# A change to a kernel

A Trainium2 kernel in raw Bass for eight cores. Each change is traced through the code before it is run; then its result is given, and at the end why.

## The inputs

From the reference program:

~~~python
kernel_name = 'mk_lm_tower_d2_tok_ids2048_r4_9e42ef'
~~~

The reference program's inputs, by name, type and shape, before any split over the cores:

~~~text
x: int32 [4, 512]
L0_tok_ts_w: float32 [129]
L0_tok_pos_w: float32 [1023]
L0_attn_wq_a: float32 [384, 512]
L0_attn_q_norm_w: float32 [384]
L0_attn_wq_b: float32 [3072, 384]
L0_attn_wkv_a: float32 [192, 512]
L0_attn_kv_norm_w: float32 [128]
L0_attn_wkv_b: float32 [4096, 128]
L0_attn_wo: float32 [512, 2048]
L0_ffn_w_gate_up: float32 [2816, 512]
L0_ffn_w_down: float32 [512, 1408]
L1_attn_wq: float32 [512, 512]
L1_attn_wk: float32 [512, 256]
L1_attn_wv: float32 [512, 256]
L1_attn_wo: float32 [512, 512]
L1_ffn_c_fc: float32 [512, 2048]
L1_ffn_c_proj: float32 [512, 2048]
~~~

## The kernel

This version passes the check below. Parts that the changes do not touch are left out, as marked.

~~~python
from contextlib import ExitStack
import numpy as np
import concourse.bass as bass
from concourse import mybir
F32 = mybir.dt.float32
F32R = mybir.dt.float32r
BF16 = mybir.dt.bfloat16
I32 = mybir.dt.int32
ALU = mybir.AluOpType
ACT = mybir.ActivationFunctionType
AX = mybir.AxisListType.X
P = 128
NCORES = 8
S = 512
D = 512
TT = S // P
NT = TT
KT = D // P
QT = TT // 2
NH = 16
LORA = 128
QLORA = 384
QK = QLORA // P
ROPE = 64
QKV0 = QLORA + LORA + ROPE
SCALE0 = float(LORA + ROPE) ** -0.5
INTER = 1408
# ... lines 28 to 30 left out
PAIRS, HALVES, HALF = NH // 2, NH, S // 2
FF = 2048
HD = 32
# ... lines 34 to 40 left out
C_ROPEQ, C_ALL = C_N, C_N + 2 * S
def constants(half):
    c = np.zeros((P, C_ALL), np.float32)
    r = np.arange(P)
    c[:, C_ID:C_ID + P] = np.eye(P)
    c[:, C_MASK:C_MASK + P] = np.where(r[None, :] <= r[:, None], 0.0, -1e30)
    pos = np.arange(S, dtype=np.float32)
    inv = (1.0 / 10000.0 ** (np.arange(0, ROPE, 2, dtype=np.float32) / ROPE)).astype(np.float32)
# ... lines 49 to 55 stand in the diff
    ang = (pos[:, None] * inv[None, :]).astype(np.float32)
    cos, sin = np.cos(ang), np.sin(ang)
    t = np.concatenate([np.repeat(cos, 2, 1), np.stack([-sin, sin], -1).reshape(S, HD)], 1)
    t = t.reshape(TT, P, 2 * HD)
    c[:, C_RK1:C_RK1 + TT * 2 * HD] = t.transpose(1, 0, 2).reshape(P, -1)
    t = t[QT * half:QT * (half + 1)] * SCALE1
    c[:, C_RQ1:C_RQ1 + QT * 2 * HD] = t.transpose(1, 0, 2).reshape(P, -1)
# ... lines 63 to 65 left out
def small_rows(ts_w, q_norm_w, kv_norm_w, following):
    c = np.zeros((P, S_N), np.float32)
    r = np.arange(P)
    c[:, S_TS:S_TS + PASSES] = np.repeat(ts_w[:BUCKETS].reshape(PASSES, BPP).T, P // BPP, axis=0)
    c[:, S_QN:S_QN + QK] = q_norm_w.reshape(QK, P).T
    c[:, S_KV] = kv_norm_w
    c[:, S_GRP] = r // 32
    c[:, S_ID32:S_ID32 + 32] = (r[:, None] % 32 == np.arange(32)[None, :])
    c[:, S_EXT:S_EXT + NT * 4] = np.concatenate([following.reshape(NT * 4, 32).T] * 4, 0).view(np.float32)
    return c
def tower_kernel(nc, a, out):
    ctx = ExitStack()
    with ctx:
        def sb(name, shape, dt=F32, c=ctx, side="left"):
            return c.enter_context(nc.sbuf_tensor(name, shape, dt, side=side))
        def sem(name, c=ctx):
            return c.enter_context(nc.semaphore(name))
# ... lines 83 to 88 left out
        PS = ctx.enter_context(nc.psum_tensor("PS", [P, 8, 512], F32))
        H = sb("H", [P, NT, D])
        CST = sb("CST", [P, C_N])
        IDB = sb("IDB", [P, P], BF16)
        MASKB = sb("MASKB", [P, P], BF16)
        STAT = sb("STAT", [P, TT, 6])
        MV = sb("MV", [P, TT, 2])
        NHALF = sb("NHALF", [P, 2 * TT])
# ... lines 97 to 100 left out
        ident = CST[:, C_ID:C_ID + P]
        SML = sb("SML", [P, S_N])
        TSC, QNW, KVW = SML[:, S_TS:S_TS + PASSES], SML[:, S_QN:S_QN + QK], SML[:, S_KV:S_KV + 1]
# ... lines 104 to 112 left out
        def barrier(eng, clears=False):
# ... lines 114 to 134 left out
        WQN = sb("WQN", [P, W0_AHEAD, QLORA], F32, arena_l, "right")
# ... lines 136 to 141 left out
        OPS = sb("OPS", [P, NOP, S], F32R, arena_h)
# ... lines 143 to 148 left out
        TRIG = sb("TRIG", [P, 2, S], F32, arena_h)
        PARTS = 2
        SPAN = 4 * S // PARTS
        with ExitStack() as ar:
            XB = sb("XB", [P, S], I32, ar)
            EXTF = sb("EXTF", [P, NT * 4], F32, ar)
            BITS = sb("BITS", [P, 2, 4 * S], I32, ar)
            EXB = sb("EXB", [P, 2, 4 * S], BF16, ar)
            MSK = sb("MSK", [P, PASSES, 4 * S], BF16, ar)
            POSW = sb("POSW", [P, S + D - P], F32, ar)
            TSH = sb("TSH", [P, 3, PASSES], BF16, ar)
            TSF = sb("TSF", [P, 3, PASSES], F32, ar)
            TSR = sb("TSR", [P, 2, PASSES], F32, ar)
# ... lines 162 to 164 left out
            SQ = sb("SQ", [P, 2, QLORA + LORA], F32, ar)
# ... lines 166 to 168 left out
            KR = sb("KR", [P, 2, 2, ROPE], F32, ar)
            QL = sb("QL", [P, 2, QLORA], F32, ar)
            CN = sb("CN", [P, 2, LORA], F32, ar)
            KP = sb("KP", [P, 2, 2 * ROPE], F32, ar)
# ... lines 173 to 196 left out
        def part(t, u, x):
# ... lines 198 to 213 left out
        def rope_weights(eng, p):
            eng.dma_start(WR[:, p % 2, :, :], a["wpe"][p].rearrange("(k p) c -> p k c", p=P)).then_inc(wr_loaded[p % 2], 16)
# ... lines 216 to 233 left out
        def e_sync(eng):
# ... lines 235 to 237 left out
            eng.dma_start(POSW[:, :], bass.AP(a["pos_w"].tensor, 0, [[1, P], [1, S + D - P]])).then_inc(s_pos, 16)
# ... lines 239 to 255 left out
        def e_pool(eng):
            eng.memset(NHALF[:, :], -0.5).then_inc(s_pre, 1)
            eng.memset(ONES[:, :], 1.0).then_inc(s_pre, 1)
            def value_low(n):
                eng.wait_ge(hi_ready, HIS * (n + 1))
                f = OPS[:, :, n * P:(n + 1) * P]
                eng.tensor_tensor(f[:, VLO, :], CN[:, n % 2, :], f[:, VH, :].bitcast(F32), ALU.subtract).then_inc(vlo_ready, 1)
# ... lines 263 to 265 left out
            def rms(n):
                eng.wait_ge(ssq_ready, 2 * n + 2)
                eng.tensor_scalar(MSQ[:, n, :], SSQ[:, n, :], 1e-6, 1.0, ALU.add, ALU.mult).then_inc(msq_ready, 1)
# ... lines 269 to 286 left out
        def e_act(eng):
            def exponent(n):
                if n >= 2:
                    eng.wait_ge(mask_ready, (n - 1) * PASSES)
                for x in range(PARTS):
                    eng.wait_ge(expo_ready, PARTS * n + x + 1)
                    eng.activation(part(EXB, n % 2, x), part(BITS, n % 2, x), ACT.Relu, bias=-127.0).then_inc(exb_ready, 1)
            def weights(*heads):
                for h in heads:
# ... lines 296 to 299 left out
                    eng.activation(flat(WQKE[:, u, :, :]), PS[:, QK_BANK, 0:QLORA], ACT.Copy).then_inc(wqk_sb, 1)
                    eng.wait_ge(wvo_ps, h + 1)
                    eng.activation(head_out_weights(h), PS[:, VO_BANK, :], ACT.Copy, scale=KVW).then_inc(wvo_sb, 1)
            def xnt(n):
# ... lines 304 to 306 left out
                eng.activation(flat(XNT[:, n % 2, :, :]), PS[:, XT_BANK0, :], ACT.Copy).then_inc(xt_ready, 1)
# ... lines 308 to 313 left out
            def latents(n):
# ... lines 315 to 318 left out
                eng.activation(CN[:, n % 2, :], RAW_C, ACT.Copy, scale=RMS[:, n, 0:1]).then_inc(latent_ready, 1)
                eng.activation(QL[:, n % 2, :], RAW_Q, ACT.Copy, scale=RMS[:, n, 1:2]).then_inc(latent_ready, 1)
            def high(n):
                f = OPS[:, :, n * P:(n + 1) * P]
                eng.wait_ge(kt_ps, n + 1)
                eng.activation(f[:, KH, :], KP_TURNED, ACT.Copy).then_inc(hi_ready, 1)
# ... lines 325 to 327 left out
                eng.activation(f[:, CH_, :], C_TURNED, ACT.Copy, scale=KVW).then_inc(hi_ready, 1)
                eng.activation(f[:, VH, :], CN[:, n % 2, :], ACT.Copy).then_inc(hi_ready, 1)
            eng.dma_start(XB[:, :], a["x"].to_broadcast([P, S])).then_inc(s_ids, 16)
# ... lines 331 to 365 left out
        def e_dve(eng):
            def table_parts():
                k = 0
                for part in range(3):
                    src = TSC if part == 0 else TSR[:, part - 1, :]
                    eng.tensor_copy(TSH[:, part, :], src).then_inc(s_tab, 1)
                    eng.wait_ge(s_tab, k + 1)
                    eng.tensor_copy(TSF[:, part, :], TSH[:, part, :]).then_inc(s_tab, 1)
                    eng.wait_ge(s_tab, k + 2)
                    k += 2
                    if part < 2:
                        eng.tensor_tensor(TSR[:, part, :], src, TSF[:, part, :], ALU.subtract).then_inc(s_tab, 1)
                        k += 1
                        eng.wait_ge(s_tab, k)
                for part in range(3):
                    eng.tensor_tensor(TAB[:, part, :, :], ID32.unsqueeze(1).to_broadcast([P, PASSES, 32]),
                                      TSF[:, part, :].unsqueeze(2).to_broadcast([P, PASSES, 32]), ALU.mult).then_inc(s_tab, 1)
            def expo(n):
                if n >= 2:
                    eng.wait_ge(exb_ready, PARTS * (n - 1))
                for r in range(4):
                    eng.tensor_scalar(BITS[:, n % 2, r * S:(r + 1) * S].bitcast(F32), XB[:, :], EXTF[:, 4 * n + r:4 * n + r + 1],
                                      None, ALU.subtract).then_inc(diff_ready, 1)
# ... lines 389 to 392 left out
            def masks(n, q0, q1):
                for q in range(q0, q1):
# ... lines 395 to 398 left out
                    eng.tensor_scalar(MSK[:, q, :], EXB[:, n % 2, :], GRP, float(BPP * q),
                                      ALU.subtract, ALU.is_equal).then_inc(mask_ready, 1)
            def add_pos(n):
# ... lines 402 to 404 left out
                eng.tensor_tensor(H[:, n, :], PS[:, n % 2, :], POSW[:, n * P:n * P + D], ALU.add).then_inc(h_ready, 1)
            def moments(n):
# ... lines 407 to 411 left out
                eng.tensor_scalar(LNS[:, LSQ, n:n + 1], MV[:, n, 1:2], 1e-5, None, ALU.add).then_inc(ln_var_ready, 1)
# ... lines 413 to 418 left out
            def rope_key(n):
# ... lines 420 to 426 left out
                eng.tensor_tensor(KR[:, u, 0, :], RAW_K, ropek[:, 0:ROPE], ALU.mult).then_inc(kr_done, 1)
                eng.tensor_tensor(KR[:, u, 1, 0:32], RAW_K[:, 32:64], ropek[:, ROPE:ROPE + 32], ALU.mult).then_inc(kr_done, 1)
                eng.tensor_tensor(KR[:, u, 1, 32:64], RAW_K[:, 0:32], ropek[:, ROPE + 32:2 * ROPE], ALU.mult).then_inc(kr_done, 1)
                eng.wait_ge(kr_done, n * 3 + 3)
                for r in range(2):
                    eng.tensor_tensor(KP[:, u, r * ROPE:(r + 1) * ROPE], KR[:, u, 0, :], KR[:, u, 1, :],
                                      ALU.add).then_inc(kp_ready, 1)
            def low(n):
                f = OPS[:, :, n * P:(n + 1) * P]
                eng.wait_ge(hi_ready, HIS * n + 1)
                eng.tensor_tensor(f[:, KLO, :], KP_TURNED, f[:, KH, :].bitcast(F32), ALU.subtract).then_inc(lo_ready, 1)
                eng.wait_ge(hi_ready, HIS * n + QK + 2)
                for k in range(QK):
                    eng.scalar_tensor_tensor(f[:, QLO + k, :], PS[:, TURN_BANK0, k * P:(k + 1) * P], QNS[:, k:k + 1],
                                             f[:, QH + k, :].bitcast(F32), ALU.mult, ALU.subtract).then_inc(lo_ready, 1)
                eng.scalar_tensor_tensor(f[:, CLO, :], C_TURNED, KVW, f[:, CH_, :].bitcast(F32),
                                         ALU.mult, ALU.subtract).then_inc(lo_ready, 1)
# ... lines 444 to 462 left out
            eng.tensor_copy(IDB[:, :], ident).then_inc(s_pre, 1)
# ... lines 464 to 489 left out
        def e_pe(eng):
# ... lines 491 to 514 left out
            def xt(n):
# ... lines 516 to 520 left out
                for k in range(KT):
                    mm = eng.transpose(PS[:, XT_BANK0, k * P:(k + 1) * P], XN[:, n % 2, k * P:(k + 1) * P], ident)
                mm.then_inc(xt_ps, 1)
            def raw(n, *tiles):
                for k in tiles:
# ... lines 526 to 532 left out
                    eng.matmul(PS[:, RAW_BANK, :], XNT[:, n % 2, k, :], WA[:, k, 0:QLORA + LORA], start=(k == 0), stop=(k == KT - 1))
                    mm = eng.matmul(RAW_K, XNT[:, n % 2, k, :], WA[:, k, QLORA + LORA:], start=(k == 0), stop=(k == KT - 1))
                if k == KT - 1:
                    mm.then_inc(raw_ps, 1)
            def turn(n):
# ... lines 538 to 541 left out
                eng.transpose(KP_TURNED, KP[:, u, :], ident)
                eng.wait_ge(latent_ready, 2 * n + 2)
                eng.transpose(C_TURNED, CN[:, u, :], ident)
                for k in range(QK):
                    mm = eng.transpose(PS[:, TURN_BANK0, k * P:(k + 1) * P], QL[:, u, k * P:(k + 1) * P], ident)
# ... lines 547 to 590 left out
        CUT, RING = INTER // 2, 3
# ... lines 592 to 596 left out
        FW = sb("FW", [P, RING, CUT], F32, arena_q, "right")
# ... lines 598 to 600 left out
        fw_in = [sem("fw_in%d" % i) for i in range(RING)]
# ... lines 602 to 611 left out
        def ring_load(eng, i):
            if i >= RING:
                eng.wait_ge(fw_used, i - RING + 1)
            if i < T1:
                src = a["w_gate_up"].rearrange("(p t) k -> t p k", p=P)[i]
            elif i < NATURAL:
                t, c = divmod(i - T1, 2)
                src = a["w_down"].rearrange("(p t) k -> t p k", p=P)[t][:, c * CUT:(c + 1) * CUT]
            elif i < NATURAL + KT * 4:
                k, c = divmod(i - NATURAL, 4)
                src = a["w1T"][k * P:(k + 1) * P, c * CUT:(c + 1) * CUT]
            else:
                k = i - NATURAL - KT * 4
                src = a["w2T"][k * P:(k + 1) * P, :]
            eng.dma_start(FW[:, i % RING, 0:ring_cols(i)], src).then_inc(fw_in[i % RING], 16)
# ... lines 627 to 634 left out
        def sum_load(eng, i):
# ... lines 636 to 638 left out
            if i < SUMS // 2:
                k, c = divmod(i, FF // D)
                src = a["c_fc"][k * P:(k + 1) * P, c * D:(c + 1) * D]
            else:
                k = i - SUMS // 2
                src = a["c_projT"][k * P:(k + 1) * P, :]
            eng.dma_start(WVO[:, i % SRING, :], src).then_inc(gs_in[i % SRING], 16)
        def sum_act(eng, i):
            w = WVO[:, i % SRING, :]
            eng.wait_ge(gs_in[i % SRING], 16 * (i // SRING + 1))
            eng.activation(w, w, ACT.Abs, accum_out=GABS[:, i:i + 1]).then_inc(gs_used, 1)
        def head_pieces(h):
            if 1 <= h <= SCALE_AT:
                return range(PEAKS * (h - 1), PEAKS * h)
# ... lines 653 to 659 stand in the diff
                   for r in range(2) for c0, c1 in ((0, ROWS1), (ROWS1, ROWS1 + ROWS2))]
            if h == SCALE_AT + 1:
                eng.wait_ge(fw_scale, 2)
                for r in range(2):
                    eng.dma_start(scr[2 * r], FSC[:, r, 0:T1]).then_inc(fw_scr, 16)
                    eng.dma_start(scr[2 * r + 1], FSC[:, r, T1:]).then_inc(fw_scr, 16)
# ... lines 666 to 671 left out
        def weight_peak(eng, i):
            eng.wait_ge(fw_in[i % RING], 16 * (i // RING + 1))
            ins = eng.tensor_reduce(FAM[:, i:i + 1], FW[:, i % RING, 0:ring_cols(i)], AX, ALU.max, apply_absolute_value=True)
# ... lines 675 to 690 left out
        def weight_mul(eng, i):
            w = FW[:, i % RING, 0:ring_cols(i)]
            eng.wait_ge(fw_in[i % RING], 16 * (i // RING + 1))
# ... lines 694 to 696 left out
        def weight_round(eng, i):
            eng.wait_ge(fw_mul, i - NATURAL + 1)
            eng.tensor_scalar(piece_rows(i)[1], FW[:, i % RING, 0:ring_cols(i)], MAGIC, MAGIC, ALU.add, ALU.subtract)\
# ... lines 700 to 706 left out
                weight_peak(eng, PEAKS * h + j)
            elif h == SCALE_AT and j == 0:
                weight_scales(eng)
            elif h > MULS_AT and j < MULS:
                weight_round(eng, head_muls(h - 1)[j])
        with ExitStack() as ar:
# ... lines 713 to 724 stand in the diff
            OTL = sb("OTL", [P, 2, S], F32R, ar)
            VOH = sb("VOH", [P, 2, D], F32R, ar)
            VOL = sb("VOL", [P, 2, D], F32R, ar)
        arena_q.close()
        arena_h.close()
# ... lines 730 to 732 left out
        PIECE, PIECES = FF // 2, 4 * KT
# ... lines 734 to 741 left out
        def piece_load(eng, i):
# ... lines 743 to 748 left out
            else:
                src = a["c_projT"].rearrange("(c k p) n -> c p k n", p=P, k=2)[i - PIECES // 2]
                eng.dma_start(GW[:, u, :].rearrange("p (k n) -> p k n", n=D), src).then_inc(piece_in[u], 16)
        def mean_pe(eng):
            eng.matmul(PS[:, 4, 0:SUMS], ONES[:, :], GABS[:, :], start=True, stop=True).then_inc(mean_ps, 1)
        def mean_dve(eng):
            eng.wait_ge(mean_ps, 1)
            sums = PS[:, 4, 0:SUMS].rearrange("p (w i) -> p w i", w=2)
            eng.tensor_reduce(WSUM[:, :], sums, AX, ALU.add).then_inc(mean_ready, 1)
# ... lines 758 to 761 left out
        def piece_round(eng, i):
# ... lines 763 to 766 left out
            eng.tensor_scalar(w, w, WSC[:, scale:scale + 1], MAGIC, ALU.mult, ALU.add).then_inc(piece_rounded, 1)
# ... lines 768 to 771 left out
        def piece_out(eng, i):
            if i < PIECES // 2:
                q = CFQ[:, i // 2, (i % 2) * PIECE:(i % 2 + 1) * PIECE]
            else:
                k = 2 * (i - PIECES // 2)
# ... lines 777 to 783 stand in the diff
        ot_ps = sem("ot_ps")
# ... lines 785 to 802 stand in the diff
            return h + 1 + (part or 0)
        def weights_low(eng, h):
            u, (ready, count) = h % 2, vo_at(h)
# ... lines 806 to 811 stand in the diff
                        eng.wait_ge(wqk_out[u], 16 * (NH // 2))
                if h >= 2:
                    eng.wait_ge(wl_ready, h - 1)
                    head_weights(eng, h % 2, h)
                if h % 2 == 0 and h // 2 + 2 < PAIRS:
# ... lines 817 to 828 stand in the diff
                if h < VO_POOL:
                    weights_low(eng, h)
                for i in head_muls(h):
                    weight_mul(eng, i)
                if h + 2 < NH:
# ... lines 834 to 837 left out
                rstd_pool(eng, n, MV, f_moments_ready, f_var_ready, f_rstd_ready)
                fx_norm_pool(eng, n)
        def a_dve(eng):
            def query_low(h, u):
                eng.wait_ge(qn_hi, h + 1)
# ... lines 843 to 863 stand in the diff
                eng.tensor_reduce(NMX[:, u, i:i + 1], PS[:, bank, col:col + (i + 1) * P], AX, ALU.max, negate=True)\
                   .then_inc(max_ready, 1)
            def tile_recip(h, u, i):
                eng.wait_ge(p_ready, h * TT + i + 1)
                eng.reciprocal(RSUM[:, u, i:i + 1], SUM[:, u, i:i + 1]).then_inc(rs_ready, 1)
            def turned_low(h, u, i):
                eng.wait_ge(pt_hi, h * 3 + i)
                if i == 1:
                    eng.tensor_tensor(PTL[:, 0, 0:P], PS[:, PTB, 0:P], PTH[:, 0, 0:P].bitcast(F32), ALU.subtract)
                col = P if i == 1 else 0
                eng.tensor_tensor(PTL[:, 0:i + 1, i * P:(i + 1) * P],
                                  PS[:, PTB, col:col + (i + 1) * P].rearrange("p (k q) -> p k q", q=P),
                                  PTH[:, 0:i + 1, i * P:(i + 1) * P].bitcast(F32), ALU.subtract).then_inc(pt_ready, 1)
            def head_out(h, u, part=None):
                q = out_part(part)
                eng.wait_ge(ot_hi, out_count(h, part))
                eng.tensor_tensor(OTL[:, u, q], PS[:, QB, q], OTH[:, u, q].bitcast(F32), ALU.subtract).then_inc(ot_ready, 1)
            rope(0)
            rope_low(0)
            query_low(0, 0)
            rope(1)
            rope_low(1)
            tile_max(0, 0, 0)
            tile_max(0, 0, 1)
            for h in range(NH):
# ... lines 889 to 902 left out
                if h == 0:
                    rope_low(2)
# ... lines 905 to 909 left out
                weight_dve(eng, h, 3)
                turned_low(h, u, 2)
                for j in range(halves_by(h), halves_by(h + 1)):
                    rope(j)
                weight_dve(eng, h, 4)
# ... lines 915 to 925 stand in the diff
            for i in head_muls(NH - 1):
                weight_round(eng, i)
            fx_dve(eng, 0)
        def a_act(eng):
            def query_high(h, u):
                eng.wait_ge(qn_ps, h + 1)
# ... lines 932 to 939 stand in the diff
                    eng.activation(PTH[:, 0, 0:P], PS[:, PTB, 0:P], ACT.Copy)
                col = P if i == 1 else 0
                eng.activation(PTH[:, 0:i + 1, i * P:(i + 1) * P],
                               PS[:, PTB, col:col + (i + 1) * P].rearrange("p (k q) -> p k q", q=P), ACT.Copy).then_inc(pt_hi, 1)
            def tile_exp(h, u, i):
                bank, col = tile_at(u, i)
# ... lines 946 to 952 stand in the diff
            def out_high(h, u, part=None):
                q = out_part(part)
                eng.wait_ge(ot_ps, out_count(h, part))
                eng.activation(OTH[:, u, q], PS[:, QB, q], ACT.Copy).then_inc(ot_hi, 1)
            rope_high(0)
            query_high(0, 0)
            rope_high(1)
            for h in range(NH):
# ... lines 961 to 966 left out
                tile_exp(h, u, TT - 1)
# ... lines 968 to 980 left out
                for j in range(halves_by(h), halves_by(h + 1)):
# ... lines 982 to 985 left out
        def a_pe(eng):
# ... lines 987 to 996 left out
            def query_rope(j):
                p, i = divmod(j, 2)
                q = slice(i * HALF, (i + 1) * HALF)
                eng.wait_ge(rl_ready, p + 1)
                for k in range(QK):
                    mm = split_product(rope_psum(j), (WRH[:, p % 2, k, :], WRL[:, p % 2, k, :]),
                                       (OPS[:, QH + k, q], OPS[:, QLO + k, q]), k == 0, k == QK - 1)
# ... lines 1004 to 1010 stand in the diff
                        eng.wait_ge(p_ready, h * TT - 1)
                elif i == 2:
                    if h:
                        eng.wait_ge(p_ready, h * TT)
                else:
                    eng.wait_ge(p_ready, h * TT + 2)
                for r in ((0, 1) if i == 1 else (i,)):
                    w = (r + 1) * P
                    t = slice(r * P, w)
                    bank, col = tile_at(u, r)
                    o = PS[:, bank, col:col + w]
                    split_product(o, (QNH[:, u, t], QNL[:, u, t]), (OPS[:, CH_, 0:w], OPS[:, CLO, 0:w]), True, False)
                    stack = QPS[:, 2 * (p % 2) + e, t]
                    eng.matmul(o, stack, OPS[:, KH, 0:w], start=False, stop=False)
                    eng.matmul(o, stack, OPS[:, KLO, 0:w], start=False, stop=False)
                    mm = eng.matmul(o[:, t], IDB[:, :], MASKB[:, :], start=False, stop=True)
                mm.then_inc(s_ps, 1)
            def turn(h, u, i):
                eng.wait_ge(pn_ready, h * TT + i + 1)
# ... lines 1030 to 1039 stand in the diff
                eng.wait_ge(pt_ready, h * 3 + (1 if part == 0 else 3))
                eng.wait_ge(qp_prod, ROTATIONS * halves_by(h + 1))
                tiles = range(tokens.stop // P)
                for k in tiles:
                    q = slice(max(tokens.start, k * P), tokens.stop)
                    mm = split_product(PS[:, QB, q], (OPS[:, VH, k * P:(k + 1) * P], OPS[:, VLO, k * P:(k + 1) * P]),
                                       (PTH[:, k, q], PTL[:, k, q]), k == 0, k == tiles[-1])
                mm.then_inc(ot_ps, 1)
            def project(h, u, tiles, part=None):
                eng.wait_ge(ot_ready, out_count(h, part))
                eng.wait_ge(*vo_at(h))
                for t in tiles:
                    q = slice(t * P, (t + 1) * P)
# ... lines 1053 to 1061 left out
            for h in range(NH):
# ... lines 1063 to 1075 left out
                for j in range(halves_by(h), halves_by(h + 1)):
                    eng.wait_ge(qn_ready, h + 2)
# ... lines 1078 to 1090 left out
        KC = KVH * HD
        KT1 = sb("KT1", [P, KVH, S], F32R)
        VB = sb("VB", [P, TT, KVH, HD + 1], F32)
        BXT = sb("BXT", [P, TT, KT, P], F32)
# ... lines 1095 to 1100 left out
        KS = sb("KS", [P, KC], F32)
# ... lines 1102 to 1129 left out
        KEY_BANK = (0, 0, 0, 3)
        LSQ, LRSTD, LNM, LAX, LSX, LRX, KSQ, KRSTD, KNM = range(9)
        def rstd_pool(eng, n, moments, s_moments, s_v, s_rstd, rows=(LSQ, LRSTD, LNM)):
            sq, rs, nm = (LNS[:, r, n:n + 1] for r in rows)
            eng.wait_ge(s_moments, 2 * n + 2)
            eng.tensor_scalar(sq, moments[:, n, 1:2], 1e-5, 1.0, ALU.add, ALU.mult).then_inc(s_v, 1)
# ... lines 1136 to 1142 left out
        def attention_residual(eng, t):
            eng.wait_ge(w_done, t + 1)
            eng.tensor_tensor(H[:, t, :], PS[:, t, :], H[:, t, :], ALU.add).then_inc(res_done, 1)
            eng.wait_ge(res_done, t + 1)
            moments_dve(eng, t, H, STAT, MV, f_moments_ready)
        def fx_norm_pool(eng, n):
            eng.wait_ge(f_rstd_ready, n + 1)
            eng.tensor_scalar(FXN[:, n, :], H[:, n, :], LNS[:, LNM, n:n + 1], LNS[:, LRSTD, n:n + 1], ALU.add, ALU.mult)\
               .then_inc(f_normed, 1)
        def fx_round_pool(eng, n):
            eng.wait_ge(f_step_ready, 2 * n + 2)
            eng.tensor_scalar(FXN[:, n, :], FXN[:, n, :], LNS[:, LRX, n:n + 1], MAGIC, ALU.mult, ALU.add).then_inc(f_rounded, 1)
        def fx_act(eng, n):
            eng.wait_ge(f_turned_ps, n + 1)
            eng.activation(flat(FXT[:, n, :, :]), PS[:, 0, :], ACT.Copy, bias=-MAGIC).then_inc(f_turned, 1)
# ... lines 1158 to 1174 left out
        def key_rotate_dve(eng, n):
# ... lines 1176 to 1178 left out
            src, c0 = PS[:, KEY_BANK[n], 0:KC], C_RK1 + n * 2 * HD
# ... lines 1180 to 1188 left out
        def key_low_dve(eng, n):
            eng.wait_ge(k_high, n + 1)
            k = STKK[:, :, :, :].rearrange("p h (x y) d -> p h x y d", y=2)
            for x in range(2):
                eng.tensor_tensor(k[:, :, x, 1, :], KS[:, :].rearrange("p (h d) -> p h d", d=HD),
                                  k[:, :, x, 0, :].bitcast(F32), ALU.subtract).then_inc(k_low, 1)
        def own_tokens_dve(eng):
            own, other = CST[:, C_OWN:C_OWN + 1], CST[:, C_OWN + 1:C_OWN + 2]
            eng.wait_ge(k_turned, NT)
            eng.tensor_scalar(QXT[:, :, :, :], BXT[:, QT:, :, :], other, None, ALU.mult).then_inc(q_own_ready, 1)
# ... lines 1199 to 1201 left out
        def key_sum_pool(eng, n):
# ... lines 1203 to 1205 left out
            eng.tensor_tensor(KS[:, :], KA[:, :], KB[:, :], ALU.add).then_inc(k_rotated, 1)
        def key_norm_pool(eng, n):
# ... lines 1208 to 1210 left out
            eng.tensor_scalar(BXN[:, n % 2, :], H[:, n, :], LNS[:, KNM, n:n + 1], LNS[:, KRSTD, n:n + 1],
                              ALU.add, ALU.mult).then_inc(k_normed, 1)
        def key_inputs_act(eng, n):
            eng.wait_ge(k_turned_ps, n + 1)
            eng.activation(flat(BXT[:, n, :, :]), PS[:, KEY_BANK[n], :], ACT.Copy).then_inc(k_turned, 1)
        def key_values_act(eng, n):
            eng.wait_ge(k_rotations, 3 * n + 3)
            eng.activation(VB[:, n, :, 0:HD], PS[:, KEY_BANK[n], KC:].rearrange("p (h d) -> p h d", d=HD), ACT.Copy).then_inc(k_values_ready, 1)
        def key_high_act(eng, n):
# ... lines 1220 to 1223 left out
            src = KS[:, :].rearrange("p (h d) -> p h d", d=HD)
            eng.activation(k[:, :, :, 0, :], src.unsqueeze(2).to_broadcast([P, KVH, 2, HD]), ACT.Copy).then_inc(k_high, 1)
        def key_turned_act(eng, n):
            for c in range(KVH // 4):
                eng.wait_ge(k_stack_ps, 2 * n + c + 1)
                eng.activation(KT1[:, 4 * c:4 * c + 4, n * P:(n + 1) * P],
                               PS[:, KTB[c], :].rearrange("p (g q) -> p g q", q=P), ACT.Copy).then_inc(k_stacked, 1)
# ... lines 1231 to 1268 left out
        def f_dve(eng):
# ... lines 1270 to 1295 left out
            def residual(n, u):
# ... lines 1297 to 1300 left out
                eng.tensor_tensor(H[:, n, :], H[:, n, :], FO[:, :], ALU.add).then_inc(f_out_added, 1)
# ... lines 1302 to 1509 left out
        def b_dve(eng):
            def rotate(t):
# ... lines 1512 to 1514 left out
                src, c0 = PS[:, 1 + t, :], C_RQ1 + t * 2 * HD
# ... lines 1516 to 1524 left out
            def query_sum(t):
                eng.wait_ge(b_rotations, 3 * t + 3)
                eng.tensor_tensor(RS[:, t, :], RA, RB, ALU.add).then_inc(b_rotated, 1)
            def low(t, g):
# ... lines 1529 to 1531 left out
                eng.tensor_tensor(STK[:, h, 2:4, :], r.unsqueeze(2).to_broadcast([P, NH // 2, 2, HD]),
                                  STK[:, h, 0:2, :].bitcast(F32), ALU.subtract).then_inc(b_low, 1)
# ... lines 1534 to 1581 left out
        def b_act(eng):
            def high(t, g):
# ... lines 1584 to 1588 left out
                eng.activation(STK[:, h, 0:2, :], r.unsqueeze(2).to_broadcast([P, NH // 2, 2, HD]), ACT.Copy).then_inc(b_high, 1)
            def stacks(t, g):
                for c in range(QCHUNKS // 2 * g, QCHUNKS // 2 * (g + 1)):
                    i = QCHUNKS * t + c
                    eng.wait_ge(b_stack_ps, i + 1)
                    eng.activation(QT1[:, 4 * c:4 * c + 4, t * P:(t + 1) * P],
                                   PS[:, 5 + i % 3, :].rearrange("p (g q) -> p g q", q=P), ACT.Copy).then_inc(b_stacked, 1)
            key_inputs_act(eng, 3)
            eng.activation(HP, H[:, 0:QT, :], ACT.Copy, scale=CST[:, C_OWN:C_OWN + 1]).then_inc(own_rows_ready, 1)
# ... lines 1598 to 1618 left out
            def turned(m):
# ... lines 1620 to 1622 left out
                eng.activation(PT1[:, m % 3, 1, :], PS[:, 5, :], ACT.Copy).then_inc(b_turned1, 1)
# ... lines 1624 to 1630 left out
            for t in range(QT):
                eng.wait_ge(b_out_ps, t + 1)
                eng.activation(flat(AOT[:, t % 2, :, :]), PS[:, 4 + t, :], ACT.Copy).then_inc(b_out_turned, 1)
# ... lines 1634 to 1734 left out
        def g_dve(eng):
            def residual(t):
                eng.wait_ge(b_project_ps, t + 1)
                eng.tensor_tensor(prow(t), PS[:, OUT_BANK[t], :], prow(t), ALU.add).then_inc(b_residual_added, 1)
# ... lines 1739 to 1741 left out
            def norm(n):
                eng.wait_ge(g_rstd_ready, n + 1)
                eng.tensor_scalar(GXN[:, n, :], prow(n), GMV[:, n, 0:1], LNS[:, LRSTD, n:n + 1],
                                  ALU.subtract, ALU.mult).then_inc(g_normed, 1)
            def low(n):
                eng.wait_ge(g_high, n + 1)
                eng.tensor_tensor(GXL[:, n, :], PS[:, XT_BANK[n], :], GXH[:, n, :].bitcast(F32), ALU.subtract).then_inc(g_low, 1)
# ... lines 1749 to 1754 left out
            def rounded(n, c):
                eng.wait_ge(g_square_ready, CHUNKS * n + c + 1)
                q = slice(c * 512, (c + 1) * 512)
                eng.tensor_scalar(GQ[:, n, q], GR1[:, n, q], MAGIC, MAGIC, ALU.add, ALU.subtract).then_inc(g_steps_ready, 1)
            def turned(c):
                eng.wait_ge(g_steps_ps, CHUNKS + c + 1)
                dst, src = turned_copy(1, c)
                eng.tensor_copy(dst, src).then_inc(g_steps_turned[1], 1)
# ... lines 1763 to 1809 left out
        def g_act(eng):
            def high(n):
                eng.wait_ge(g_turned_ps, n + 1)
                eng.activation(GXH[:, n, :], PS[:, XT_BANK[n], :], ACT.Copy).then_inc(g_high, 1)
# ... lines 1814 to 1821 left out
            def turned(c):
                eng.wait_ge(g_steps_ps, c + 1)
                dst, src = turned_copy(0, c)
                eng.activation(dst, src, ACT.Copy).then_inc(g_steps_turned[0], 1)
# ... lines 1826 to 1844 left out
        def g_pe(eng):
            def xt(n):
                eng.wait_ge(g_normed, n + 1)
                for k in range(KT):
                    mm = eng.transpose(PS[:, XT_BANK[n], k * P:(k + 1) * P], GXN[:, n, k * P:(k + 1) * P], ident)
# ... lines 1850 to 1960 left out
def layouts(inputs):
    g = {v: np.ascontiguousarray(inputs[k]) for k, v in NAMES.items()}
    x = np.asarray(inputs["x"])
    def columns_reversed(w):
        return np.ascontiguousarray(np.asarray(w)[:, ::-1])
    def rows_reversed(w):
        return np.ascontiguousarray(np.asarray(w)[::-1])
    small = [np.asarray(inputs[k]) for k in ("L0_tok_ts_w", "L0_attn_q_norm_w", "L0_attn_kv_norm_w")]
    g["pos_w"] = rows_reversed(inputs["L0_tok_pos_w"])
# ... lines 1970 to 1976 stand in the diff
    g["wqkv"] = rows_reversed(np.concatenate([inputs["L1_attn_wq"], inputs["L1_attn_wk"], inputs["L1_attn_wv"]], 1))
    g["wo1"] = columns_reversed(inputs["L1_attn_wo"])
    g["c_fc"] = rows_reversed(inputs["L1_ffn_c_fc"])
    g["c_projT"] = columns_reversed(np.asarray(inputs["L1_ffn_c_proj"]).T)
    cores = []
    for core in range(NCORES):
# ... lines 1983 to 1985 left out
        own["x"] = np.ascontiguousarray(seq[None, ::-1])
        own["small"] = small_rows(*small, np.concatenate([seq[1:], seq[-1:]]))
        cores.append(own)
    return cores
def kernel(**inputs):
# ... lines 1991 to 2001 left out
    rows = np.concatenate([r.results[c]["out_0"][:, ::-1] for c in range(NCORES)], 0)
    return rows.reshape(NCORES // 2, S, D)
~~~

## The check

Each version is built for the chip and then run in the instruction-level simulator with its race detector on. The run must end, and the outputs must be finite and agree with the reference within bounds. A version can fail by a data race, a semaphore race, a deadlock, NaN or inf, wrong values, a read of memory that it has not written, or a refusal by the build. The simulator fills memory that was never written with NaN and refuses most reads of bytes that still belong to an earlier tile. The race detector takes semaphore waits and drains, with what follows from them, as order. Queue order serves between TensorE's matmuls and transposes, except in the row-tile case below; on another engine it does not order a compute instruction's write after an earlier compute instruction's read, whatever the distance. It also counts as data races, when nothing orders them, two engines on one PSUM bank and 32-partition quadrant, reads included; two matmuls from different row tiles of one tiling mode into one bank and quadrant; and two Pool instructions in which different Q7 cores both read or both write the same 16 partitions, the cores being counted from each operand's start partition. A wait on an engine's compute instruction covers its earlier compute instructions. Most reads of SBUF or PSUM bytes last written under another tensor's name are refused, padding included.

## Change 1, to the kernel above

~~~diff
--- before.py
+++ after.py
@@ -49,7 +49,7 @@
     ang = (pos[:, None] * inv[None, :]).astype(np.float32)
     cos, sin = np.cos(ang), np.sin(ang)
     c[:, C_ROPEQ:C_ROPEQ + S] = np.concatenate([cos] * 4, 1).T
-    c[:, C_ROPEQ + S:C_ALL] = np.concatenate([sin, -sin] * 2, 1).T
+    c[:, C_ROPEQ + S:C_ALL] = np.concatenate([sin, sin, -sin, -sin], 1).T
     k = np.concatenate([cos, cos, -sin, sin], 1).reshape(TT, P, 2 * ROPE)
     c[:, C_ROPEK:C_ROPEK + TT * 2 * ROPE] = k.transpose(1, 0, 2).reshape(P, -1)
     inv = (1.0 / 10000.0 ** (np.arange(0, HD, 2, dtype=np.float32) / HD)).astype(np.float32)
@@ -653,7 +653,8 @@
             return head_muls(h - 1)
         def weight_sync(eng, h):
             for i in head_pieces(h):
-                ring_load(eng, i)
+                if i >= RING:
+                    ring_load(eng, i)
             for i in head_sums(h - 1):
                 sum_load(eng, i)
             scr = [scale_scr[r:r + 1, c0:c1].rearrange("o (p t) -> (o p) t", p=P)
@@ -713,12 +714,13 @@
             QNH = sb("QNH", [P, 2, S], F32R, ar)
             QNL = sb("QNL", [P, 2, S], F32R, ar)
             QPC = sb("QPC", [P, HALF], F32, ar)
-            QPF = sb("QPF", [P, HALF], F32, ar)
+            QPF = sb("QPF", [P, 2, HALF], F32R, ar)
+            QPH = sb("QPH", [P, 2, HALF], F32R, ar)
             QPS = sb("QPS", [P, 4, S], F32R, ar)
             NMX = sb("NMX", [P, 2, TT], F32, ar)
             SUM = sb("SUM", [P, 2, TT], F32, ar)
             RSUM = sb("RSUM", [P, 2, TT], F32, ar)
-            PR = sb("PR", [P, TT, S], F32, ar)
+            PR = sb("PR", [P, TT * (TT + 1) // 2 * P], F32, ar)
             PTH = sb("PTH", [P, TT, S], F32R, ar)
             PTL = sb("PTL", [P, TT, S], F32R, ar)
             OTH = sb("OTH", [P, 2, S], F32R, ar)
@@ -777,7 +779,7 @@
                 q = flat(CPQ[:, k:k + 2, :])
             eng.wait_ge(piece_clipped, i + 1)
             eng.activation(q, GW[:, i % GRING, :], ACT.Copy, bias=-MAGIC).then_inc(piece_used, 1)
-        qn_hi = sem("qn_hi"); qp_prod = sem("qp_prod"); qp_sum = sem("qp_sum"); qp_hi = sem("qp_hi")
+        qn_hi = sem("qn_hi"); qp_prod = sem("qp_prod"); qp_sum = sem("qp_sum"); qp_hi = sem("qp_hi"); qp_low = sem("qp_low")
         qn_ready = sem("qn_ready"); qp_ready = sem("qp_ready")
         s_ps = sem("s_ps"); max_ready = sem("max_ready"); p_ready = sem("p_ready"); rs_ready = sem("rs_ready")
         pn_ready = sem("pn_ready"); pt_ps = sem("pt_ps"); pt_hi = sem("pt_hi"); pt_ready = sem("pt_ready")
@@ -785,18 +787,27 @@
         ot_ready = sem("ot_ready"); ot_hi = sem("ot_hi"); vo_hi = sem("vo_hi")
         vo_ready = [sem("vo_ready_pool"), sem("vo_ready_vector")]; w_done = sem("w_done"); res_done = sem("res_done")
         SB, PTB, QB = 4, 6, 7
-        HALF_AHEAD, ROTATIONS = 3, 5
+        HALF_AHEAD, ROTATIONS, MOVES = 3, 3, 4
         def tile_at(u, i):
             return (SB + 1 - u, 0) if i == 2 else (SB + u, P if i == 1 else 0)
         def rope_psum(j):
             return PS[:, 1 + j if j < HALF_AHEAD else QB, 0:HALF]
         def halves_by(h):
             return min(HALVES, HALF_AHEAD + h)
-        def rope_stack(j, e):
+        def probs(i):
+            return PR[:, i * (i + 1) // 2 * P:(i + 1) * (i + 2) // 2 * P]
+        def rope_move(eng, j):
             p, i = divmod(j, 2)
-            return QPS[:, 2 * (p % 2) + e, i * HALF:(i + 1) * HALF]
-        def rows_of(e):
-            return slice(e * ROPE, (e + 1) * ROPE)
+            eng.wait_ge(qp_low, j + 1)
+            if p >= 2:
+                eng.wait_ge(s_ps, 3 * (2 * p - 2))
+            for y, part in enumerate((QPH, QPF)):
+                src = part[:, j % 2, :].rearrange("(x e r) n -> e x r n", x=2, e=2)
+                for e in range(2):
+                    stack = QPS[y * ROPE:(y + 1) * ROPE, 2 * (p % 2) + e, i * HALF:(i + 1) * HALF]
+                    eng.dma_start(stack.rearrange("(x r) n -> x r n", x=2), src[e]).then_inc(qp_ready, 16)
+        def rope_ready(eng, halves):
+            eng.wait_ge(qp_ready, 16 * MOVES * halves)
         def out_part(part):
             return slice(0, S) if part is None else slice(part * HALF, (part + 1) * HALF)
         def out_count(h, part):
@@ -806,6 +817,10 @@
             eng.wait_ge(vo_hi, h + 1)
             eng.tensor_tensor(VOL[:, u, :], head_out_weights(h), VOH[:, u, :].bitcast(F32), ALU.subtract).then_inc(ready, 1)
         def a_sync(eng):
+            for i in range(RING):
+                ring_load(eng, i)
+            for j in range(HALF_AHEAD - 1):
+                rope_move(eng, j)
             for h in range(NH):
                 if h == 2:
                     for u in range(2):
@@ -817,12 +832,13 @@
                     eng.wait_ge(rl_ready, h // 2 + 1)
                     rope_weights(eng, h // 2 + 2)
                 weight_sync(eng, h)
+                if HALF_AHEAD - 1 <= h + 1 < HALVES:
+                    rope_move(eng, h + 1)
             weight_sync(eng, NH)
         def a_pool(eng):
             def normalise(h, u, i):
                 eng.wait_ge(rs_ready, h * TT + i + 1)
-                eng.tensor_scalar(PR[:, i, 0:(i + 1) * P], PR[:, i, 0:(i + 1) * P], RSUM[:, u, i:i + 1],
-                                  1.0, ALU.mult, ALU.mult).then_inc(pn_ready, 1)
+                eng.tensor_scalar(probs(i), probs(i), RSUM[:, u, i:i + 1], 1.0, ALU.mult, ALU.mult).then_inc(pn_ready, 1)
             for h in range(NH):
                 for i in range(TT):
                     normalise(h, h % 2, i)
@@ -843,21 +859,22 @@
                 eng.tensor_tensor(QNL[:, u, :], PS[:, QB, :], QNH[:, u, :].bitcast(F32), ALU.subtract).then_inc(qn_ready, 1)
             def rope(j):
                 q = slice((j % 2) * HALF, (j % 2 + 1) * HALF)
+                full = QPF[:, j % 2, :].bitcast(F32)
                 eng.wait_ge(qp_ps, j + 1)
                 if j:
-                    eng.wait_ge(qp_ready, 2 * j)
+                    eng.wait_ge(qp_sum, j)
+                if j >= 2:
+                    rope_ready(eng, j - 1)
                 eng.tensor_tensor(QPC[:, :], rope_psum(j), TRIG[:, 0, q], ALU.mult).then_inc(qp_prod, 1)
-                for r in range(0, P, ROPE // 2):
-                    other = r ^ (ROPE // 2)
-                    eng.tensor_tensor(QPF[other:other + ROPE // 2, :], rope_psum(j)[r:r + ROPE // 2, :],
-                                      TRIG[r:r + ROPE // 2, 1, q], ALU.mult).then_inc(qp_prod, 1)
+                for r in (0, ROPE):
+                    eng.tensor_tensor(full[ROPE - r:2 * ROPE - r, :], rope_psum(j)[r:r + ROPE, :],
+                                      TRIG[r:r + ROPE, 1, q], ALU.mult).then_inc(qp_prod, 1)
                 eng.wait_ge(qp_prod, ROTATIONS * (j + 1))
-                eng.tensor_tensor(QPF[:, :], QPF[:, :], QPC[:, :], ALU.add).then_inc(qp_sum, 1)
+                eng.tensor_tensor(full, full, QPC[:, :], ALU.add).then_inc(qp_sum, 1)
             def rope_low(j):
-                eng.wait_ge(qp_hi, 2 * j + 2)
-                for e in range(2):
-                    eng.tensor_tensor(rope_stack(j, e)[rows_of(1 - e), :], QPF[rows_of(e), :],
-                                      rope_stack(j, e)[rows_of(e), :].bitcast(F32), ALU.subtract).then_inc(qp_ready, 1)
+                eng.wait_ge(qp_hi, j + 1)
+                eng.tensor_tensor(QPF[:, j % 2, :], QPF[:, j % 2, :].bitcast(F32), QPH[:, j % 2, :].bitcast(F32),
+                                  ALU.subtract).then_inc(qp_low, 1)
             def tile_max(h, u, i):
                 bank, col = tile_at(u, i)
                 eng.wait_ge(s_ps, h * 3 + max(i, 1))
@@ -915,11 +932,11 @@
                 if not more:
                     head_out(h, u, 0)
                 turned_low(h, u, 3)
-                for j in range(halves_by(h), halves_by(h + 1)):
-                    rope_low(j)
                 if more:
                     tile_max(h + 1, 1 - u, 0)
                     tile_max(h + 1, 1 - u, 1)
+                for j in range(halves_by(h), halves_by(h + 1)):
+                    rope_low(j)
             for t in range(2):
                 attention_residual(eng, t)
             head_out(NH - 1, 1, 1)
@@ -932,8 +949,9 @@
                 eng.activation(QNH[:, u, :], PS[:, QB, :], ACT.Copy).then_inc(qn_hi, 1)
             def rope_high(j):
                 eng.wait_ge(qp_sum, j + 1)
-                for e in range(2):
-                    eng.activation(rope_stack(j, e)[rows_of(e), :], QPF[rows_of(e), :], ACT.Copy).then_inc(qp_hi, 1)
+                if j >= 2:
+                    rope_ready(eng, j - 1)
+                eng.activation(QPH[:, j % 2, :], QPF[:, j % 2, :].bitcast(F32), ACT.Copy).then_inc(qp_hi, 1)
             def turned_high(h, u, i):
                 eng.wait_ge(pt_ps, h * 3 + i)
                 if i == 1:
@@ -946,7 +964,7 @@
                 if i == 0 and h:
                     eng.wait_ge(pt_ps, h * 3)
                 eng.wait_ge(max_ready, h * TT + max(i, 1) + 1)
-                eng.activation(PR[:, i, 0:(i + 1) * P], PS[:, bank, col:col + (i + 1) * P], ACT.Exp,
+                eng.activation(probs(i), PS[:, bank, col:col + (i + 1) * P], ACT.Exp,
                                bias=NMX[:, u, i:i + 1], accum_out=SUM[:, u, i:i + 1]).then_inc(p_ready, 1)
             def weights_high(h, u):
                 eng.activation(VOH[:, u, :], head_out_weights(h), ACT.Copy).then_inc(vo_hi, 1)
@@ -1004,7 +1022,7 @@
                 mm.then_inc(qp_ps, 1)
             def scores(h, u, i):
                 p, e = divmod(h, 2)
-                eng.wait_ge(qp_ready, 2 * (2 * p + (1 if i == 1 else 2)))
+                rope_ready(eng, 2 * p + (1 if i == 1 else 2))
                 if i == 1:
                     eng.wait_ge(qn_ready, h + 1)
                     if h:
@@ -1030,10 +1048,10 @@
                 if 3 * h + i > 1:
                     eng.wait_ge(pt_ready, h * 3 + i - 1)
                 if i == 1:
-                    eng.transpose(PS[:, PTB, 0:P], PR[:, 0, 0:P], ident)
+                    eng.transpose(PS[:, PTB, 0:P], probs(0), ident)
                 col = P if i == 1 else 0
                 for k in range(i + 1):
-                    mm = eng.transpose(PS[:, PTB, col + k * P:col + (k + 1) * P], PR[:, i, k * P:(k + 1) * P], ident)
+                    mm = eng.transpose(PS[:, PTB, col + k * P:col + (k + 1) * P], probs(i)[:, k * P:(k + 1) * P], ident)
                 mm.then_inc(pt_ps, 1)
             def values(h, part=None):
                 tokens = out_part(part)
@@ -1970,7 +1988,8 @@
     g["woT"] = columns_reversed(np.asarray(inputs["L0_attn_wo"]).T)
     g["waT"] = rows_reversed(np.concatenate([inputs["L0_attn_wq_a"], inputs["L0_attn_wkv_a"]], 0).T)
     wpe = np.asarray(inputs["L0_attn_wq_b"]).reshape(NH, LORA + ROPE, QLORA)[:, LORA:]
-    g["wpe"] = np.ascontiguousarray(wpe.reshape(NH // 2, 2 * ROPE, QLORA).transpose(0, 2, 1))
+    wpe = wpe.reshape(NH // 2, 2, 2, ROPE // 2, QLORA).transpose(0, 4, 2, 1, 3)
+    g["wpe"] = np.ascontiguousarray(wpe.reshape(NH // 2, QLORA, 2 * ROPE))
     g["w1T"] = rows_reversed(np.asarray(inputs["L0_ffn_w_gate_up"]).T)
     g["w_down"] = rows_reversed(inputs["L0_ffn_w_down"])
     g["w2T"] = columns_reversed(np.asarray(inputs["L0_ffn_w_down"]).T)
~~~

### Trace

1. Hunks in order. Constants: the sine table's row order changes. `weight_sync` skips pieces below RING. Allocation: QPF becomes [P,2,HALF] F32R, QPH is new with the same shape, PR is packed. Semaphores: `qp_low` is new. ROTATIONS goes from 5 to 3, and MOVES = 4 is new. `probs`, `rope_move` and `rope_ready` replace `rope_stack` and `rows_of`. `a_sync` loads the ring up front and issues moves 0 and 1, then move h+1 in heads 1 to 14. `normalise`, `tile_exp` and `turn` use `probs`. `rope`, `rope_low` and `rope_high` work on QPF/QPH slots j%2. `rope_low` comes after the tile_max calls. `scores` waits through `rope_ready`. In `layouts`, `wpe` is permuted.

2. Space. PR falls from 4·512·4 = 8192 B to 10·128·4 = 5120 B, saving 3072 B. QPF grows from 1024 to 2048 B and QPH adds 2048 B, together 3072 B. The sum is unchanged.

3. Does the packed PR hold each tile apart? probs(0) is 0:128, probs(1) 128:384, probs(2) 384:768 and probs(3) 768:1280. Widths are (i+1)·P, as before, and `turn` slices inside them. There is no overlap.

4. Row order. `wpe.reshape(NH // 2, 2, 2, ROPE // 2, QLORA).transpose(0, 4, 2, 1, 3)` gives columns x, e, r, so row = 64x + 32e + r. The partner of x=0 is 64 rows away. `full[ROPE - r:2 * ROPE - r, :]` for r=0 writes rows 64:128 from PSUM rows 0:64 times TRIG rows 0:64 (sin), and for r=64 it writes rows 0:64 from rows 64:128 times -sin. The table `[sin, sin, -sin, -sin]` has that order, and the old one had sin for x=0 and -sin for x=1. The values agree. Each piece reads one PSUM input and one SBUF input. Products per half are 1+2 = 3 = ROTATIONS, so the PE wait on `qp_prod` still closes.

5. Stack layout. The destination has high in rows 0:64 and low in 64:128 for both e, with row 32x + r inside each. Before, e=1 had the halves swapped. KP carries the rotated key twice (`for r in range(2)`), so KH and KLO are the same in both halves and the swap does not matter.

6. Slot reuse. `rope(j)` for j ≥ 2 waits `rope_ready(eng, j - 1)`, which names moves 0..j-2, before it writes slot j%2 of QPF. `rope_high` does the same for QPH. For j=3 this is count 128, moves 0 and 1. QPC is protected by `qp_sum, j`. By intent this closes, provided a count names particular moves; step 8 takes that up.

7. Progress. Can DVE and sync wait on each other? In head h the DVE runs rope(h+3), which needs moves 0..h+1. Sync issues move h+1 at the end of its head h, needing qp_low ≥ h+2. rope_low(h+1) ran in DVE head h-2, or in head 0 for j=2. For h=0 the moves are 0 and 1, issued up front. The `s_ps` wait for p ≥ 2 names head 2p-3's scores: move 4 wants s_ps ≥ 6, heads 0 and 1, issued at sync head 3. The peak loads for head h serve `weight_peak(eng, PEAKS * h + j)`, that is, they run ahead of the DVE's pieces or level with its earlier ones. The lines between are partly left out, and no cycle appears in the printed ones.

8. Count on `qp_ready`. All moves increment one semaphore, four DMAs of 16 each. Move 0 goes out at qp_low ≥ 1 and move 1 at qp_low ≥ 2. Nothing between them waits for move 0 to complete. PE's `scores(0,0,1)` waits 64. Can move 1 contribute? Yes: 48 from move 0 and 16 from move 1 make 64, since the DMA page says completion is not FIFO per issuing engine and that two DMAs in flight on one semaphore can fill each other's count. The bound from rope(j) lets move j start after move j-2, and moves 0 and 1 can overlap. The wait of 64 can be met by different increments. This is a semaphore race if the kernel ever runs.

9. The DMA operands. `stack.rearrange("(x r) n -> x r n", x=2)` on QPS has dim 0 stepping 32 partitions and dim 1 stepping one partition. `src[e]` has dim 0 stepping 64 partitions and dim 1 one. Both sides are SBUF. The DMA page states that an SBUF-side pattern whose non-leading dim steps whole partitions builds on the chip's path but mis-addresses, because partitions come from dim 0 only. These patterns have that form on both sides. The rows for r=1..31 would then not land where `scores` reads them. That is another fault.

10. Dtype of those DMAs. QPS is `sb("QPS", [P, 4, S], F32R, ar)`, and QPH and QPF are F32R too. Does equal dtype make this a plain copy? The Trainium skill's DMA page says no: a float32r source is read as float32, so a float32r destination always casts, and a DMA that casts must be issued from GpSimd. It adds that this limit is enforced at build time. `rope_move(eng, j)` is called only from `a_sync`, whose eng is the sync queue by its name (the line that binds it is left out). Neither side is bitcast to F32, although `rope` and `rope_low` do bitcast for their engine reads. So the first `eng.dma_start(stack.rearrange(...), src[e])`, for j=0, y=0, e=0, is an HWDGE DMA with an F32R destination. The printed loads that share that queue go to F32 tensors such as FW, so they do not meet the rule.

11. Remaining engine operands. `rope_low` writes QPF F32R from two SBUF inputs on partitions 0:128, in place and elementwise, with the same start quadrant. `rope_high` writes QPH F32R on ScalarE. Both are legal. The early ring loads 0..2 skip the wait (`if i >= RING`), and later `weight_sync` calls skip them, so fw_in receives each piece once.

12. Weighing. The arithmetic, PR packing and space hold. The move is faulty in three ways: an F32R destination in a DMA from the sync queue, partition steps in a non-leading SBUF dim, and a shared semaphore with two moves in flight. The first is met while the kernel is being built, on every schedule, before any simulation. The other two would show only at run time, the semaphore race being the likeliest if the build accepted the DMA. The forecast is a refusal by the build at the first `dma_start` in `rope_move`.

Verdict before the run: the build refuses it (chance of passing: 6 in 100).

### Result

The version was refused by the build.

~~~text
AssertionError: Cannot rearrange SBTensorHandle or PSumTensorHandle across different partitions
  line 1919, in tower_kernel: @block.sync
  line 1924, in _: a_sync(eng)
  line 823, in a_sync: rope_move(eng, j)
  line 805, in rope_move: src = part[:, j % 2, :].rearrange("(x e r) n -> e x r n", x=2, e=2)
~~~

## Trying a fix

The message says that a rearrange of an SBUF tensor may not cross partitions. It comes at `src = part[:, j % 2, :].rearrange("(x e r) n -> e x r n", x=2, e=2)`, which the change added: it splits the 128 partitions into three dims. `stack.rearrange("(x r) n -> x r n", x=2)` has the same slip, as step 9 found. Each transfer needs one run of partitions: source rows 64x+32e to +32, destination rows 64y+32x to +32. That is 2·2·2 = 8 DMAs, so `MOVES` must be 8. Two faults wait behind it. By step 10, an F32R destination casts and needs the Pool queue, which keeps the F32R type that `scores` reads. By step 8, consecutive moves share `qp_ready`; one semaphore per slot `j % 2` is needed.

~~~diff
--- before.py
+++ after.py
@@ -781,5 +781,5 @@
             eng.activation(q, GW[:, i % GRING, :], ACT.Copy, bias=-MAGIC).then_inc(piece_used, 1)
         qn_hi = sem("qn_hi"); qp_prod = sem("qp_prod"); qp_sum = sem("qp_sum"); qp_hi = sem("qp_hi"); qp_low = sem("qp_low")
-        qn_ready = sem("qn_ready"); qp_ready = sem("qp_ready")
+        qn_ready = sem("qn_ready"); qp_ready = [sem("qp_ready%d" % i) for i in range(2)]
         s_ps = sem("s_ps"); max_ready = sem("max_ready"); p_ready = sem("p_ready"); rs_ready = sem("rs_ready")
         pn_ready = sem("pn_ready"); pt_ps = sem("pt_ps"); pt_hi = sem("pt_hi"); pt_ready = sem("pt_ready")
@@ -788,5 +788,5 @@
         vo_ready = [sem("vo_ready_pool"), sem("vo_ready_vector")]; w_done = sem("w_done"); res_done = sem("res_done")
         SB, PTB, QB = 4, 6, 7
-        HALF_AHEAD, ROTATIONS, MOVES = 3, 3, 4
+        HALF_AHEAD, ROTATIONS, MOVES = 3, 3, 8
         def tile_at(u, i):
             return (SB + 1 - u, 0) if i == 2 else (SB + u, P if i == 1 else 0)
@@ -803,10 +803,14 @@
                 eng.wait_ge(s_ps, 3 * (2 * p - 2))
             for y, part in enumerate((QPH, QPF)):
-                src = part[:, j % 2, :].rearrange("(x e r) n -> e x r n", x=2, e=2)
                 for e in range(2):
-                    stack = QPS[y * ROPE:(y + 1) * ROPE, 2 * (p % 2) + e, i * HALF:(i + 1) * HALF]
-                    eng.dma_start(stack.rearrange("(x r) n -> x r n", x=2), src[e]).then_inc(qp_ready, 16)
+                    for x in range(2):
+                        d0, s0 = y * ROPE + x * 32, x * ROPE + e * 32
+                        eng.dma_start(QPS[d0:d0 + 32, 2 * (p % 2) + e, i * HALF:(i + 1) * HALF],
+                                      part[s0:s0 + 32, j % 2, :]).then_inc(qp_ready[j % 2], 16)
         def rope_ready(eng, halves):
-            eng.wait_ge(qp_ready, 16 * MOVES * halves)
+            for u in range(2):
+                count = (halves + 1 - u) // 2
+                if count:
+                    eng.wait_ge(qp_ready[u], 16 * MOVES * count)
         def out_part(part):
             return slice(0, S) if part is None else slice(part * HALF, (part + 1) * HALF)
@@ -820,6 +824,4 @@
             for i in range(RING):
                 ring_load(eng, i)
-            for j in range(HALF_AHEAD - 1):
-                rope_move(eng, j)
             for h in range(NH):
                 if h == 2:
@@ -833,6 +835,4 @@
                     rope_weights(eng, h // 2 + 2)
                 weight_sync(eng, h)
-                if HALF_AHEAD - 1 <= h + 1 < HALVES:
-                    rope_move(eng, h + 1)
             weight_sync(eng, NH)
         def a_pool(eng):
@@ -840,5 +840,9 @@
                 eng.wait_ge(rs_ready, h * TT + i + 1)
                 eng.tensor_scalar(probs(i), probs(i), RSUM[:, u, i:i + 1], 1.0, ALU.mult, ALU.mult).then_inc(pn_ready, 1)
+            for j in range(HALF_AHEAD - 1):
+                rope_move(eng, j)
             for h in range(NH):
+                if HALF_AHEAD - 1 <= h + 1 < HALVES:
+                    rope_move(eng, h + 1)
                 for i in range(TT):
                     normalise(h, h % 2, i)
~~~

Plain partition slices leave no rearrange, and Pool may issue the casting DMA. Move j+2 follows `rope(j + 2)`, which waits for move j, so uncounted increments on a slot come after the counted ones. In Pool head h the move waits for `rope_low(h + 1)`, from DVE head h-2 (head 0 for h = 1), and for scores up to head h-2, so no cycle is printed. Risks are the cast of F32R data, one more semaphore, and left-out waits. Chance of passing: 66 in 100.

The patched version passed the check.

The run confirms that plain slices of 32 partitions build, and that Pool may issue the F32R transfers in the simulator; nothing was run on a chip. It cures the refusal. The split of `qp_ready` and the move from the sync queue to Pool were not tested alone, so neither is proven necessary. The Pool queue now holds the waits of `rope_move`, and each move takes twice as many DMAs. The risk named in left-out waits did not show.

## Why change 1 failed

The rule that decides the case is the builder's, stated by its message: a `rearrange` of an SBUF or PSUM tensor may not cross partitions. It applies when the view is made, so the queue and the dtype of the later DMA play no part.

The row order x, e, r of the permuted `wpe` is what made `rope_move` need the regrouping. Before the change, `rope_high` and `rope_low` wrote the stack directly through `rope_stack(j, e)[rows_of(e), :]` and its counterpart. Those are plain slices of 64 partitions, and no DMA carried the rows.

The DMA page describes SBUF-side partition steps in a later dim as building and mis-addressing; here the builder refused the rearrange itself.

On a chip. The build refuses this version, so no program exists and nothing reaches a chip.

The trace in hindsight. The verdict, a refusal by the build, was right, but its cause and place were not those of the run. Step 9 found the deciding patterns, with dim 0 stepping 64 and 32 partitions, and did not count them as a build fault.

- Step 7, "The peak loads for head h serve `weight_peak(eng, PEAKS * h + j)`": `head_pieces(h)` returns `range(PEAKS * (h - 1), PEAKS * h)`, so for 1 <= h <= SCALE_AT the sync queue's head h handles the pieces that the DVE reads in its head h-1.
- Step 9, "builds on the chip's path": the DMA page says so, but this builder refuses the rearrange.
- Step 10, "the first `eng.dma_start(stack.rearrange(...), src[e])`": that call is not reached, since the `src` line above it asserts.
- Step 12, "The first is met while the kernel is being built": the rearrange is met first. No run tried a float32r DMA from the sync queue.
- Step 12, "The other two would show only at run time": one of the two is the partition pattern, which stopped the build. The forecast place is wrong for the same reason.

Step 8's shared count, 48 + 16 = 64, was not run. The patched version has none of the three: it slices plain partitions, issues the F32R moves from Pool, and counts each parity on its own semaphore. Step 7 rested partly on left-out lines.

To carry over. When a change adds a DMA between SBUF tensors, check whether any `rearrange` splits or reorders the partition axis, and evaluate the operand expressions before judging the DMA that uses them. Copy regrouped partitions with separate plain slices, and recount the semaphore total.
